# A change to a kernel

A Trainium2 kernel in Tile. Each change is traced through the code before it is run; then its result is given, and at the end why.

## The inputs

From the reference program:

~~~python
kernel_name = 'mk_conv_attn_hybrid_d2_conv_nchw128_f0ea8f'
~~~

The reference program's inputs, by name, type and shape:

~~~text
x: float32 [4, 128, 64, 64]
L0_conv_w_off: float32 [18, 128, 3, 3]
L0_conv_b_off: float32 [18]
L0_conv_w_mask: float32 [9, 128, 3, 3]
L0_conv_b_mask: float32 [9]
L0_conv_weight: float32 [128, 128, 3, 3]
L0_conv_bias: float32 [128]
L1_attn_rx_theta: float32 [8]
L1_attn_ry_theta: float32 [8]
L1_attn_w_comb: float32 [128, 128]
L1_attn_b_comb: float32 [128]
L1_attn_w1: float32 [512, 8]
L1_attn_b1: float32 [512]
L1_attn_w2: float32 [128, 512]
L1_attn_b2: float32 [128]
L1_attn_g1: float32 [128]
L1_attn_beta1: float32 [128]
L1_attn_g2: float32 [128]
L1_attn_beta2: float32 [128]
L1_ffn_router_w: float32 [128, 8]
L1_ffn_router_b: float32 [8]
L1_ffn_expert_w: float32 [8, 128, 128]
L1_ffn_expert_b: float32 [8, 128]
~~~

## The kernel

This version passes the check below. Parts that the changes do not touch are left out, as marked.

~~~python
import math
from contextlib import ExitStack
import concourse.bass as bass
import concourse.tile as tile
from concourse import mybir
from concourse.masks import make_identity
from concourse._compat import with_exitstack
F32 = mybir.dt.float32
I32 = mybir.dt.int32
F32R = mybir.dt.float32r
AF = mybir.ActivationFunctionType
ALU = mybir.AluOpType
AX = mybir.AxisListType
PE = mybir.EngineType.PE
DVE = mybir.EngineType.DVE
PSUM = bass.MemoryType.PSUM
DRAM = bass.MemoryType.DRAM
P = 128
C = 128
HH = 64
WW = 64
NPOS = HH * WW
NBLK = NPOS // P
CH = 512
NCH = NPOS // CH
KK = 9
HEADS = 16
HD = 8
NGRP = 4
FFN = 512
NE = 8
TW = WW + 3
LO = -2.0
HI = HH + 0.5
ROUND = 12582912.0
LAG = 2
SHARE = ((0, 2, 4, 6), (0, 1, 2, 3, 4, 5, 6)) * 2
NKT = 8
NP2 = 8
NV = 4
NF2 = 13
QW = 12
QG = 4 * QW
QR = HEADS * QW + 24
PI2_A = 6.28125
PI2_B = 2.0 * math.pi - PI2_A
SIN = (-0.1666666596354223, 0.00833324210801853, -0.00019822735835019672, 2.6347445557912756e-06)
class Beside:
    STEP = 1.82
    RATE = 0.44
    LATE = 0.50
    def __init__(self):
        self.now = self.credit = self.dve = self.pool = self.bank = 0.0
        self.lock = None
        self.rate = self.RATE
        self.queue = []
    def add(self, name, gen, rank, first=False):
        job = dict(name=name, gen=gen, rank=rank, late=not first, ready=self.now, need=None)
        if self._next(job):
            self.queue.append(job)
            self._sort()
    def _sort(self):
        self.queue.sort(key=lambda j: (j["rank"], j["late"]))
    def _next(self, job):
        job["need"] = next(job["gen"], None)
        return job["need"] is not None
    def _run(self, job):
        pe, dve, lat, hold, _ = job["need"]
        end = self.now
        if pe:
            end = self.now + 0.45 + pe
            self.credit -= pe
        if dve:
            self.dve = max(self.dve, end + (0.2 if pe else 0.0)) + dve
            end = self.dve
        if pe and hold is not None:
            self.bank = end
            self.lock = job if hold else None
        job["ready"] = end + lat if lat >= 0.0 and (pe or lat) else self.now
        self.floor = 0.0
        if not self._next(job):
            self.queue.remove(job)
        job["ready"] = max(job["ready"], self.floor)
    def _fits(self, job, backlog):
        pe, dve, lat, hold, after = job["need"]
        if max(job["ready"], after) > self.now + 0.3:
            return False
        if (dve or not pe) and self.dve - self.now > backlog:
            return False
        return not pe or hold is None or not (
            self.lock not in (None, job) or (self.lock is None and self.bank > self.now + 0.4)
        )
    def step(self, backlog):
        self.now += self.STEP
        self.credit = min(self.credit + self.rate, self.RATE)
        for fills, limit in ((False, min(0.8, backlog)), (True, backlog), (False, backlog)):
            for _ in range(1 if fills else 8):
                job = next(
                    (j for j in self.queue
                     if (j["need"][0] > 0) == fills and self._fits(j, limit)), None
                )
                if job is None or (fills and self.credit - job["need"][0] < -self.LATE):
                    break
                self._run(job)
    def rank(self, name, rank):
        for j in self.queue:
            if j["name"] == name:
                j["rank"] = rank
        self._sort()
    def has(self, name):
        return any(j["name"] == name for j in self.queue)
    def force(self, name):
        job = next(j for j in self.queue if j["name"] == name)
        if self.lock not in (None, job):
            job = self.lock
        pe, dve, lat, hold, after = job["need"]
        self.now = max(self.now, job["ready"], after, self.dve - 2.0, self.bank if pe else 0.0)
        self.credit = 0.0
        self._run(job)
    def gathered(self):
        self.pool = max(self.pool, self.now + 1.0) + 5.2
        return self.pool + 6.0
    def powered(self):
        self.pool = max(self.pool, self.dve + 0.2) + 1.1
        self.floor = self.pool + 0.3
    def drain(self, name=None):
        while True:
            left = [j for j in self.queue if name is None or j["name"] == name]
            if not left:
                return
            job = left[0] if left[0]["need"][3] is None else self.lock or left[0]
            self._run(job)
FREE = -1.0
def need(pe=0.0, dve=0.0, lat=0.0, hold=False, after=0.0):
    return pe, dve, lat, hold, after
def ve(n, ops=1):
    return ops * (0.17 + n / 960.0)
MM256 = 0.44
MM128 = 0.23
def tr(n):
    return 0.13 + 0.115 * n
# ... lines 142 to 164 left out
):
    nc = tc.nc
    NB = x.shape[0]
    xf = x.rearrange("b c h w -> b c (h w)")
    of = out.rearrange("b c h w -> b c (h w)")
    cpool = ctx.enter_context(tc.tile_pool(name="const", bufs=1))
    big = ctx.enter_context(tc.tile_pool(name="big", bufs=1))
    work = ctx.enter_context(tc.tile_pool(name="work", bufs=2))
    dram = ctx.enter_context(tc.tile_pool(name="table", bufs=1, space=DRAM))
    ps_s = ctx.enter_context(tc.tile_pool(name="ps_s", bufs=3, space=PSUM))
    ps_a = ctx.enter_context(tc.tile_pool(name="ps_a", bufs=1, space=PSUM))
    ps_m = ctx.enter_context(tc.tile_pool(name="ps_m", bufs=1, space=PSUM))
    beside = Beside()
    prepared = {}
    progress = {}
    featuring = []
    alone = []
    def misc(name):
        if alone:
            return ps_s.tile([P, 2, 512], F32, tag="sc", name=name)[:, 0, :]
        return ps_m.tile([P, 512], F32, tag="misc", name=name)
    def by_columns(dst, lhsT, rhs, start, stop):
        for c in range(0, P, 32):
            nc.tensor.matmul(
                dst[c : c + 32], lhsT=lhsT[:, c : c + 32], rhs=rhs, start=start, stop=stop
            )
    ident = cpool.tile([P, P], F32, name="ident")
    make_identity(nc, ident)
    expo = cpool.tile([P, 4], F32, name="expo")
    nc.vector.memset(expo, -0.5)
    def load(ap, shape, name):
        t = cpool.tile(shape, F32, name=name)
        nc.scalar.dma_start(out=t, in_=ap)
        return t
    def load_bc(ap, n, name):
        t = cpool.tile([P, n], F32, name=name)
        nc.scalar.dma_start(out=t, in_=ap.to_broadcast([P, n]))
        return t
    gm = load(gmean, [P, P], "gm")
    wom_sb = cpool.tile([P, KK, 32], F32, name="wom_sb")
    nc.vector.memset(wom_sb, 0.0)
    nc.scalar.dma_start(out=wom_sb[:, :, :27], in_=wom)
    bom_sb = cpool.tile([P, 1], F32, name="bom_sb")
# ... lines 208 to 214 left out
    ry_sb = load_bc(ry, HD, "ry_sb")
# ... lines 216 to 218 left out
    vec_sb = cpool.tile([P, 6, C], F32, name="vec_sb")
# ... lines 220 to 222 left out
    rw_sb = cpool.tile([P, 32], F32, name="rw_sb")
# ... lines 224 to 228 left out
    w1_4 = work.tile([32, FFN], F32, tag="f2", name="w1_4", bufs=NF2)
    for i in range(4):
        nc.scalar.dma_start(out=w1_4[HD * i : HD * (i + 1), :], in_=w1)
    is_lo = cpool.tile([32, 1], F32, name="is_lo")
    is_hi = cpool.tile([32, 1], F32, name="is_hi")
    pick = ident[:32, :32].rearrange("p (r l d) -> p l r d", l=2, d=HD)
    nc.vector.tensor_reduce(is_hi, pick[:, 0], AX.XY, ALU.add)
    nc.vector.tensor_reduce(is_lo, pick[:, 1], AX.XY, ALU.add)
    w1_h = work.tile([32, FFN], F32R, tag="f2", name="w1_h", bufs=NF2)
    w1_x = cpool.tile([32, FFN], F32R, name="w1_x")
    nc.vector.tensor_copy(w1_h, w1_4)
    nc.vector.tensor_tensor(w1_4, w1_4, w1_h.bitcast(F32), ALU.subtract)
    nc.vector.tensor_scalar(w1_h, w1_h.bitcast(F32), is_hi, None, ALU.mult)
    nc.vector.scalar_tensor_tensor(w1_x, w1_4, is_lo, w1_h.bitcast(F32), ALU.mult, ALU.add)
    down = cpool.tile([P, NE], F32, name="down")
    for e in range(NE):
        nc.vector.memset(down[:, e : e + 1], float(NE - e))
    def cosine(dst, a, n, r, cost):
        nc.vector.tensor_scalar(n, a, 1.0 / (2.0 * math.pi), ROUND, ALU.mult, ALU.add)
        nc.vector.tensor_scalar(n, n, ROUND, None, ALU.subtract)
        yield need(dve=2 * cost)
        for part in (PI2_A, PI2_B):
            nc.vector.scalar_tensor_tensor(a, n, -part, a, ALU.mult, ALU.add)
        yield need(dve=3 * cost)
        nc.vector.tensor_scalar(n, a, -1.0, -math.pi / 2.0, ALU.mult, ALU.add)
        nc.vector.scalar_tensor_tensor(a, a, -math.pi / 2.0, n, ALU.add, ALU.max)
        yield need(dve=2 * cost)
        nc.vector.tensor_tensor(n, a, a, ALU.mult)
        nc.vector.tensor_scalar(r, n, -SIN[-1], None, ALU.mult)
        yield need(dve=(len(SIN) - 1) * cost)
        for c in SIN[-2::-1]:
            nc.vector.scalar_tensor_tensor(r, r, -c, n, ALU.add, ALU.mult)
        yield need(dve=cost)
        nc.vector.scalar_tensor_tensor(dst, r, -1.0, a, ALU.add, ALU.mult)
    def rsqrt(dst, var, eps, n, tag):
        t = work.tile([P, n], F32, tag=tag, name=tag)
        nc.vector.tensor_scalar(t, var, eps, None, ALU.add)
        nc.gpsimd.tensor_tensor(dst, t, expo[:, :n], ALU.pow)
        beside.powered()
    cry = cpool.tile([P, HD], F32, name="cry")
    cry_n = cpool.tile([P, HD], F32, name="cry_n")
    cry_r = cpool.tile([P, HD], F32, name="cry_r")
    for _ in cosine(cry, ry_sb, cry_n, cry_r, 0.0):
        pass
    NFX = 2
    fxs = []
    for i in range(NFX):
        t = big.tile([P, 4, QR], F32, name=f"fx{i}")
        nc.gpsimd.memset(t, 0.0)
        h = t[:, :, : HEADS * QW].rearrange("p j (h d) -> p j h d", d=QW)
        nc.gpsimd.memset(h[:, :, :, HD : HD + 1], 1.0)
        fxs.append((t, h))
    NTAB = 2
    tabs = []
    zero = work.tile([P, 3, 4 * C], F32, tag="v", name="zero", bufs=NV)[:TW, :2]
    nc.vector.memset(zero, 0.0)
    for i in range(NTAB):
        t = dram.tile([TW * TW, 4 * C], F32, name=f"tab{i}")
        tv = t.rearrange("(y x) c -> y x c", x=TW)
        for s in (0, TW - 2):
            nc.sync.dma_start(out=tv[s : s + 2].rearrange("y x c -> x y c"), in_=zero)
            nc.sync.dma_start(out=tv[2 : TW - 2, s : s + 2, :], in_=zero[: TW - 4])
        tabs.append(t)
    def parked(shape, name, n=2):
        return [
            [dram.tile(shape, F32, name=f"{name}{i}_{c}") for c in range(NCH)] for i in range(n)
        ]
    x2d = parked([P, 4, C], "x2d", NB)
    fqd = parked([NGRP, P, 4, QG + 24], "fqd")
    kTd = parked([P * NGRP, CH], "kTd")
    qTd = parked([P * NGRP, CH], "qTd")
    xtd = parked([P, 4, C], "xtd", NB)
    rdd = parked([HEADS, HD, CH // HD], "rdd", NB)
    atd = parked([NGRP, P, CH], "atd", NB)
    etd = [
        [[dram.tile([P, 4, 4 * P], F32, name=f"etd{g}_{i}_{kt}") for kt in range(4)] for i in range(2)]
        for g in range(NGRP)
    ]
    def group_norm(b, xc, got):
        st = work.tile([P, 8, 6], F32, tag="gn_st", name=f"gn_st{b}")
        for i in range(8):
            yield need(dve=ve(512))
            nc.vector.bn_stats(st[:, i, :], xc[:, 512 * i : 512 * (i + 1)])
        yield need(dve=0.3, lat=0.3)
        mv = work.tile([P, 2], F32, tag="gn_mv", name=f"gn_mv{b}")
        nc.vector.bn_aggr(mv, st)
        yield need(pe=0.31, dve=0.4, lat=0.3)
        pm = misc(f"gn_pm{b}")
        nc.tensor.matmul(pm[:, 0:1], lhsT=gm, rhs=mv[:, 0:1], start=True, stop=True)
        mg = work.tile([P, 1], F32, tag="gn_mg", name=f"gn_mg{b}")
        nc.vector.tensor_copy(mg, pm[:, 0:1])
        d = work.tile([P, 1], F32, tag="gn_d", name=f"gn_d{b}")
        nc.vector.tensor_tensor(d, mv[:, 0:1], mg, ALU.subtract)
        nc.vector.scalar_tensor_tensor(d, d, d, mv[:, 1:2], ALU.mult, ALU.add)
        yield need(pe=0.31, dve=0.2, lat=0.2)
        pv = misc(f"gn_pv{b}")
        nc.tensor.matmul(pv[:, 0:1], lhsT=gm, rhs=d, start=True, stop=True)
        rs = work.tile([P, 1], F32, tag="gn_rs", name=f"gn_rs{b}")
        rsqrt(rs, pv[:, 0:1], 1e-5, 1, "gn_t")
        got.extend((mg, rs))
    def corner_table(b, xc, mg, rs, tab):
        tv = tab.rearrange("(y x) (k c) -> y x k c", x=TW, c=C)
        for ch in range(NBLK // 8):
# ... lines 332 to 334 left out
            tok = work.tile([P, 3, 4 * C], F32, tag="v", name=f"tok{b}_{ch}", bufs=NV)
            tok = tok.rearrange("p k (q c) -> p (k q) c", c=C)[:, :8]
            for i in range(0, 8, 4):
# ... lines 338 to 344 left out
                nc.vector.tensor_copy(
                    tok[:, i : i + 4, :], pt.rearrange("p (i c) -> p i c", c=C)
                )
            for par in range(2):
                for k in range(4):
                    y0 = 16 * ch + par + 2 - k // 2
                    x0 = 2 - k % 2
                    nc.sync.dma_start(
                        out=tv[y0 : y0 + 15 : 2, x0 : x0 + WW, k, :].rearrange("y x c -> x y c"),
                        in_=tok[WW * par : WW * (par + 1)],
                    )
    def offsets(b, xn, idx, wt):
        xn3 = xn.rearrange("p (h w) -> p h w", w=WW)
        HB = NBLK // 2
        for half in range(2):
            blk = slice(HB * half, HB * (half + 1))
            def temp(name, n):
                return work.tile([P, HB, n], F32, tag="p2", name=f"{name}{b}_{half}", bufs=NP2)
# ... lines 363 to 380 left out
            oc = work.tile([P, 512], F32, tag="p2", name=f"oc{b}_{half}", bufs=NP2)
# ... lines 382 to 408 left out
            def of_axis(t, a):
                return t.rearrange("p j (k a) -> p j k a", a=2)[:, :, :, a]
# ... lines 411 to 425 left out
    def deform(b, tab, idx, wt):
        AHEAD = NV - 1
        units = [(j, kg) for j in range(NBLK) for kg in range(3)]
        def gather(j, kg):
            v = work.tile([P, 3, 4 * C], F32, tag="v", name=f"v{b}_{j}_{kg}", bufs=NV)
            for k in range(3):
                kk = 3 * kg + k
                nc.gpsimd.indirect_dma_start(
                    out=v[:, k, :], out_offset=None, in_=tab,
                    in_offset=bass.IndirectOffsetOnAxis(ap=idx[:, j, kk : kk + 1], axis=0),
                )
            return v, beside.gathered()
        def weigh(v, landed, j, kg):
            v4 = v.rearrange("p k (q c) -> p (k q) c", c=C)
            w12 = wt[:, j, 3 * kg : 3 * kg + 3, :].rearrange("p k q -> p (k q)")
            yield need(dve=ve(1536), after=landed)
            nc.vector.tensor_tensor(v4, v4, w12[:, :, None].to_broadcast([P, 12, C]), ALU.mult)
            yield need(dve=ve(768) + ve(384))
            nc.vector.tensor_tensor(v[:, :, : 2 * C], v[:, :, : 2 * C], v[:, :, 2 * C :], ALU.add)
            nc.vector.tensor_tensor(v[:, :, :C], v[:, :, :C], v[:, :, C : 2 * C], ALU.add)
        ahead = [gather(*units[n]) for n in range(AHEAD)]
        yield from weigh(*ahead[0], *units[0])
        for n, (j, kg) in enumerate(units):
# ... lines 449 to 455 left out
            if i == 0 and kg == 0:
                sT = big.tile([P, KK, CH], F32, tag="xs", name=f"sT{b}_{ch}")
                xr = work.tile([P, CH], F32, tag="p2", name=f"xr{b}_{ch}", bufs=NP2)
# ... lines 459 to 485 left out
                nc.tensor.transpose(pt[:, P * k : P * (k + 1)], xr[:, P * k : P * (k + 1)], ident)
            x2 = work.tile([P, 4, C], F32, tag="p2", name=f"x2_{b}_{ch}", bufs=NP2)
            nc.vector.tensor_copy(x2, pt.rearrange("p (i c) -> p i c", c=C))
            nc.sync.dma_start(out=x2d[b][ch], in_=x2)
            mean = work.tile([P, 4], F32, tag="lt_m", name=f"mean{b}_{ch}")
            rstd = work.tile([P, 4], F32, tag="lt_r", name=f"rstd{b}_{ch}")
            if b == 0:
                yield from features(b, ch, x2, mean, rstd)
            else:
                featuring.append(True)
                beside.add("prepare", features(b, ch, x2, mean, rstd), 0.5, True)
    def layer_norm_stats(src, mean, rstd, tag):
        mv = work.tile([P, 4, 2], F32, tag=f"{tag}_mv", name=f"{tag}_mv")
        for i in range(4):
            if i % 2 == 0:
                yield need(dve=2 * (ve(128) + 0.15))
            st = work.tile([P, 6], F32, tag=f"{tag}_st", name=f"{tag}_st", bufs=4)
            nc.vector.bn_stats(st, src[:, i, :])
            nc.vector.bn_aggr(mv[:, i, :], st)
        yield need(dve=0.2, lat=0.2)
        nc.vector.tensor_copy(mean, mv[:, :, 0])
        rsqrt(rstd, mv[:, :, 1], 1e-5, 4, f"{tag}_t")
    def normalized(dst, src, mean, rstd):
        for i in range(4):
            nc.vector.tensor_scalar(
                dst[:, i, :], src[:, i, :], mean[:, i : i + 1], rstd[:, i : i + 1],
                ALU.subtract, ALU.mult,
            )
    def features(b, ch, x2, mean, rstd):
        yield from layer_norm_stats(x2, mean, rstd, "lt")
        def temp(name, shape=(P, 4 * C), dt=F32):
            return work.tile(list(shape), dt, tag="p2", name=f"{name}{b}_{ch}", bufs=NP2)
        fx, f4 = fxs[ch % NFX]
        xt, a, n, r = temp("xt"), temp("ra"), temp("rn"), temp("rr")
        yield need(dve=ve(128, 4))
        normalized(xt.rearrange("p (i c) -> p i c", c=C), x2, mean, rstd)
        nc.sync.dma_start(out=xtd[b][ch].rearrange("p i c -> p (i c)"), in_=xt)
        yield need(dve=ve(512, 2))
        a8 = a.rearrange("p (h d) -> p h d", d=HD)
        x8 = xt.rearrange("p (h d) -> p h d", d=HD)
        nc.vector.tensor_tensor(a8, x8, rx_sb[:, None, :].to_broadcast([P, 64, HD]), ALU.add)
        yield from cosine(a, a, n, r, ve(512))
        c8 = a.rearrange("p (j h d) -> p j h d", j=4, d=HD)
        q8 = n.rearrange("p (j h d) -> p j h d", j=4, d=HD)
        yield need(dve=ve(64, 7))
# ... lines 531 to 533 left out
        yield need(dve=ve(64, 7), lat=0.2)
        nc.vector.tensor_tensor(q8[:, :, :, 1], c8[:, :, :, 0], c8[:, :, :, 1], ALU.mult)
        for d in range(2, HD):
            nc.vector.tensor_tensor(q8[:, :, :, d], q8[:, :, :, d - 1], c8[:, :, :, d], ALU.mult)
        nc.gpsimd.tensor_copy(f4[:, :, :, :HD], q8)
        for g in range(NGRP):
            nc.sync.dma_start(out=fqd[b % 2][ch][g], in_=fx[:, :, QG * g : QG * (g + 1) + 24])
        yield need(pe=tr(4), dve=ve(512, 2))
        pt = misc(f"fT_ps{b}_{ch}")
        for i in range(4):
            nc.tensor.transpose(pt[:, P * i : P * (i + 1)], n[:, P * i : P * (i + 1)], ident)
        hi, lo = temp("hiT"), temp("loT")
        nc.vector.tensor_copy(hi.bitcast(F32R), pt)
        nc.vector.tensor_tensor(lo.bitcast(F32R), pt, hi, ALU.subtract)
        for part, fT in enumerate((hi, lo)):
            kd = kTd[b % 2][ch].rearrange("(h l r d) n -> l r h d n", l=2, r=2, d=HD)
            qd = qTd[b % 2][ch].rearrange("(h r l d) n -> l r h d n", l=2, r=2, d=HD)
            for rep in range(2):
                nc.sync.dma_start(out=kd[part, rep], in_=fT)
                nc.sync.dma_start(out=qd[part, rep], in_=fT)
        prepared[b, ch] = beside.dve + 7.0
        featuring.clear()
    def prepare(b):
        xs = big.tile([P, KK, CH], F32, tag="xs", name=f"xc{b}")
        xc = xs.rearrange("p k n -> p (k n)")[:, :NPOS]
        for i in range(4):
            nc.sync.dma_start(
                out=xc[:, 1024 * i : 1024 * (i + 1)], in_=xf[b, :, 1024 * i : 1024 * (i + 1)]
            )
        tab = tabs[b % NTAB]
        yield need(lat=8.0)
        got = []
        yield from group_norm(b, xc, got)
        yield from corner_table(b, xc, *got, tab)
        idx = work.tile([P, NBLK, KK], I32, tag="idx", name=f"idx{b}", bufs=1)
        wt = work.tile([P, NBLK, KK, 4], F32, tag="wt", name=f"wt{b}", bufs=1)
        yield from offsets(b, xc, idx, wt)
        yield from deform(b, tab, idx, wt)
    def bc4(v):
        return v[:, None, :].to_broadcast([P, 4, C])
    def temp2(name, shape=(P, 4, C)):
        return work.tile(list(shape), F32, tag="f2", name=name, bufs=NF2)
    def transposed(src, tag, got):
        yield need(pe=tr(4), dve=ve(512), lat=0.2)
        pt = misc(f"{tag}_ps")
        for i in range(4):
            nc.tensor.transpose(pt[:, P * i : P * (i + 1)], src[:, i, :], ident)
        t = temp2(f"{tag}T", (P, 512))
        nc.vector.tensor_copy(t, pt)
        got.append(t)
    def attention_out(b, ch, r, aT, a4):
        yield need(dve=ve(512))
        nc.vector.tensor_tensor(r, r, bc4(b_comb), ALU.add)
        yield need(dve=ve(512), lat=0.2)
        nc.vector.tensor_tensor(aT, aT, a4.rearrange("p i c -> p (i c)"), ALU.mult)
        for i in range(4):
            if i % 2 == 0:
                yield need(pe=2 * MM128, dve=ve(512) if i else 0.0, lat=0.0 if i else FREE, hold=not i)
            if i == 0:
                po = misc(f"ao_ps{b}_{ch}")
            by_columns(
                po[:, C * i : C * (i + 1)], aT[:, P * i : P * (i + 1)], wcomb_sb, True, True
            )
        nc.vector.tensor_tensor(r, r, po.rearrange("p (i c) -> p i c", c=C), ALU.add)
        m = work.tile([P, 4], F32, tag="ln_m", name=f"m1{b}_{ch}")
        rs = work.tile([P, 4], F32, tag="ln_r", name=f"r1{b}_{ch}")
        yield from layer_norm_stats(r, m, rs, "ln")
        yield need(dve=ve(128, 4))
        normalized(a4, r, m, rs)
        yield need(dve=ve(512, 2), lat=0.2)
        nc.vector.tensor_tensor(a4, a4, bc4(g1), ALU.mult)
        nc.vector.tensor_tensor(a4, a4, bc4(beta1), ALU.add)
    def feed_forward(b, ch, x4, a4):
        z3 = [
            work.tile([P, 4, HD], F32, tag=f"zf{k}", name=f"zf{k}{b}_{ch}") for k in range(3)
        ]
        zf = z3[0]
        yield need(dve=3 * ve(32))
        nc.vector.tensor_copy(zf, a4[:, :, :HD])
        yield from cosine(zf, *z3, ve(32))
        zx = work.tile([P, 4, 4, HD], F32, tag="zx", name=f"zx{b}_{ch}")
        yield need(dve=ve(32, 4), lat=0.2)
        nc.vector.tensor_tensor(zf, zf, cry[:, None, :].to_broadcast([P, 4, HD]), ALU.mult)
        nc.vector.tensor_copy(zx[:, :, 0, :].bitcast(F32R), zf)
        nc.vector.tensor_tensor(zx[:, :, 2, :].bitcast(F32R), zf, zx[:, :, 0, :], ALU.subtract)
        nc.vector.tensor_copy(zx[:, :, 1::2, :], zx[:, :, 0::2, :])
        yield need(pe=tr(4), dve=ve(512), lat=0.2)
        pz = misc(f"z_ps{b}_{ch}")
        for i in range(4):
            nc.tensor.transpose(
                pz[:32, P * i : P * (i + 1)], zx[:, i].rearrange("p l d -> p (l d)"), ident
            )
        zT = work.tile([32, 512], F32R, tag="f2", name=f"zT{b}_{ch}", bufs=NF2)
        nc.vector.tensor_copy(zT, pz[:32, :])
        hT = []
        for f in range(FFN // P):
            yield need(pe=0.43, dve=ve(512), lat=FREE if f < 3 else 0.2)
            ph = misc(f"h_ps{b}_{ch}_{f}")
            nc.tensor.matmul(ph, lhsT=w1_x[:, P * f : P * (f + 1)], rhs=zT, start=True, stop=True)
            h = temp2(f"h{b}_{ch}_{f}", (P, 512))
            nc.vector.tensor_scalar(h, ph, b1_sb[:, f : f + 1], 0.0, ALU.add, ALU.max)
            hT.append(h)
        yield need(dve=ve(512))
        nc.vector.tensor_tensor(a4, a4, bc4(b2), ALU.add)
        for i in range(4):
            for f in range(FFN // P):
                if f % 2 == 0:
                    last = i == 3 and f == 2
                    yield need(pe=2 * MM128, dve=ve(512) if last else 0.0, lat=0.0 if last else FREE, hold=not last)
                if i == 0 and f == 0:
                    pf = misc(f"f_ps{b}_{ch}")
                by_columns(
                    pf[:, C * i : C * (i + 1)], hT[f][:, P * i : P * (i + 1)], w2_sb[:, f, :],
                    f == 0, f == FFN // P - 1,
                )
        nc.vector.tensor_tensor(a4, a4, pf.rearrange("p (i c) -> p i c", c=C), ALU.add)
        m = work.tile([P, 4], F32, tag="ln_m", name=f"m2{b}_{ch}")
        rs = work.tile([P, 4], F32, tag="ln_r", name=f"r2{b}_{ch}")
        yield from layer_norm_stats(a4, m, rs, "ln")
        yield need(dve=ve(128, 4))
        normalized(a4, a4, m, rs)
        yield need(dve=ve(512, 2))
        nc.vector.tensor_tensor(a4, a4, bc4(g2), ALU.mult)
        nc.vector.tensor_tensor(a4, a4, bc4(beta2), ALU.add)
        yield need(dve=ve(512))
        nc.vector.tensor_tensor(x4, x4, a4, ALU.add)
    def experts(b, ch, x4):
        m = work.tile([P, 4], F32, tag="ln_m", name=f"m3{b}_{ch}")
        rs = work.tile([P, 4], F32, tag="ln_r", name=f"r3{b}_{ch}")
        yield from layer_norm_stats(x4, m, rs, "ln")
        yield need(dve=ve(128, 4), lat=0.2)
        u = temp2(f"u{b}_{ch}")
        normalized(u, x4, m, rs)
        got = []
        yield from transposed(u, f"u{b}_{ch}", got)
        uT = got.pop()
        def small(name, n=NE):
            return work.tile([P, 4, n] if n > 1 else [P, 4], F32, tag=name, name=f"{name}{b}_{ch}")
        def bcx(t):
            return t[:, :, None].to_broadcast([P, 4, NE])
# ... lines 674 to 676 left out
        yield need(pe=MM128, dve=ve(128), lat=0.2)
# ... lines 678 to 683 left out
        lT = work.tile([P, P], F32, tag="lT", name=f"lT{b}_{ch}")
        nc.vector.tensor_copy(lT, pl[:, :P])
        yield need(pe=tr(1), dve=ve(32, 3), lat=2.0)
# ... lines 687 to 708 left out
        yield need(dve=ve(32, 3), lat=0.2)
# ... lines 710 to 712 left out
        yield need(pe=tr(4), dve=ve(512), lat=0.2)
# ... lines 714 to 728 left out
        for i in range(4):
# ... lines 730 to 750 left out
            nc.vector.tensor_tensor(x4[:, i, :], x4[:, i, :], w[:, 0, :], ALU.add)
        got = []
        yield from transposed(x4, f"y{b}_{ch}", got)
        nc.sync.dma_start(out=of[b, :, CH * ch : CH * (ch + 1)], in_=got.pop())
    def finish(b, ch):
        x4 = temp2(f"x4_{b}_{ch}")
        nc.sync.dma_start(out=x4, in_=x2d[b][ch])
        rows = atd[b][ch].rearrange("g (h d) n -> (g h) d n", d=32)
        aT = temp2(f"aT{b}_{ch}", (P, CH))
        nc.sync.dma_start(out=aT, in_=rows[:, :HD])
        rd = work.tile([P, CH // HD], F32, tag="rd", name=f"rd{b}_{ch}")
        nc.sync.dma_start(out=rd, in_=rows[:, HD].rearrange("h (q n) -> h q n", q=HD))
        r = temp2(f"r{b}_{ch}")
        nc.sync.dma_start(out=r, in_=xtd[b][ch])
        yield need(lat=4.0)
        yield need(dve=0.6)
        nc.vector.reciprocal(rd, rd)
        nc.sync.dma_start(out=rdd[b][ch].rearrange("h q n -> (h q) n"), in_=rd)
        a4 = temp2(f"a4_{b}_{ch}")
        nc.sync.dma_start(
            out=a4.rearrange("p i c -> p (i c)"),
            in_=rdd[b][ch].rearrange("h q n -> h (q n)")[:, None, :].to_broadcast([HEADS, HD, CH]),
        )
        yield need(lat=6.0)
        yield from attention_out(b, ch, r, aT, a4)
        yield from feed_forward(b, ch, x4, a4)
        yield from experts(b, ch, x4)
    def park_context(b, g, sc, cu):
        nc.sync.dma_start(out=atd[b][sc][g], in_=cu)
        groups[b, sc] = groups.get((b, sc), 0) + 1
        if groups[b, sc] == NGRP:
            done.append((b, sc))
            if len(active) < 2:
                beside.add("finish", finishing(), 1 + len(active))
    def turn(es, run, t):
        b, g, sc = runs[run][:3]
        c, kt = divmod(t, 4)
        st = work.tile([P, 4, 4, P], F32, tag="st", name=f"st{run}_{t}", bufs=1)
        beside.dve = max(beside.dve, beside.now + 0.9)
        for pr in range(2):
            nc.vector.transpose(
                out=st[:, :, 2 * pr : 2 * pr + 2, :].rearrange("p o h (q j) -> p o (h q) j", j=32),
                in_=es[pr].rearrange("p h (q o i) -> p o (h q) i", o=4, i=32),
            )
            beside.dve += ve(1024)
        turned = etd[g][sc % 2][kt].rearrange("(o i) r x -> r i o x", i=32)
        for r in range(4):
            nc.sync.dma_start(
                out=turned[r], in_=st[32 * r : 32 * (r + 1)].rearrange("p o h x -> p o (h x)")
            )
    def fetch(run, kt):
        e = work.tile([P, 4, 4, P], F32, tag="et", name=f"et{run}_{kt}", bufs=2)
        nc.sync.dma_start(
            out=e.rearrange("p r h x -> p (r h x)"),
            in_=etd[runs[run][1]][takes[run] % 2][kt].rearrange("p r x -> p (r x)"),
        )
        fetched[run, kt] = e, beside.now + 9.0
    def from_turned(run, acc):
        b, g, sc = runs[run][:3]
        qf = keys[b, g, takes[run]][1]
        for kt in range(4):
            e, landed = fetched.pop((run, kt))
            for half in range(2):
                yield need(pe=MM256, hold=None, after=landed)
                for t in (2 * half, 2 * half + 1):
                    for h in range(4):
                        nc.tensor.matmul(
                            acc[32 * h : 32 * (h + 1), P * kt : P * (kt + 1)],
                            lhsT=qf[:, t, QW * h : QW * h + 32],
                            rhs=e[:, :, h, 32 * t : 32 * (t + 1)],
                            start=False, stop=False,
                        )
            if kt + 2 < 4:
                fetch(run, kt + 2)
    keys, queries = {}, {}
    fetched = {}
    groups, done, active = {}, [], []
    def finishing():
        active.append(True)
        while done:
            yield from finish(*done.pop(0))
        active.pop()
    def load_keys(b, g, c):
        k = work.tile([P, CH], F32R, tag="kT", name=f"kT{b}_{g}_{c}", bufs=NKT)
        nc.sync.dma_start(out=k.bitcast(F32), in_=kTd[b % 2][c][P * g : P * (g + 1)])
        q = work.tile([P, 4, QG + 24], F32, tag="qf", name=f"qf{b}_{g}_{c}", bufs=NKT)
        nc.sync.dma_start(out=q, in_=fqd[b % 2][c][g])
        keys[b, g, c] = (k, q)
    def load_queries(run):
        b, g, sc = runs[run][:3]
        if run not in queries and (b, sc) in prepared:
            q = work.tile([P, CH], F32R, tag="qT", name=f"qT{run}", bufs=3)
            nc.sync.dma_start(out=q.bitcast(F32), in_=qTd[b % 2][sc][P * g : P * (g + 1)])
            queries[run] = q
    def scores(run, t):
        b, g = runs[run][:2]
        ps = [
            ps_s.tile([P, 2, 512], F32, tag="sc", name=f"sc{run}_{t}_{pr}") for pr in range(2)
        ]
        kT, qT = keys[b, g, t // 4][0], queries[run]
        for i in range(4):
            h = 32 * i
            nc.tensor.matmul(
                ps[i // 2][:, i % 2, :],
                lhsT=kT[h : h + 32, P * (t % 4) : P * (t % 4 + 1)],
                rhs=qT[h : h + 32, :],
                start=True, stop=True,
            )
        es = []
        for pr in range(2):
            e = work.tile([P, 2, 512], F32, tag="e", name=f"e{run}_{t}_{pr}", bufs=6)
            nc.scalar.activation(e, ps[pr], AF.Exp, scale=1.0 / math.sqrt(HD))
            es.append(e)
        return es
    def context(acc, run, t, es):
        b, g, _, ts, _ = runs[run]
        qf = keys[b, g, t // 4][1]
        for h in range(4):
            nc.tensor.matmul(
                acc[32 * h : 32 * (h + 1), :],
                lhsT=qf[:, t % 4, QW * h : QW * h + 32],
                rhs=es[h // 2][:, h % 2, :],
                start=(t == ts[0]), stop=(t == ts[-1]),
            )
    WHOLE, FIRST, MORE, LAST = range(4)
    every = range(NBLK)
    runs = []
    gives, takes = set(), {}
    for c in range(NCH):
        last = c == NCH - 1
        for sc in range(c):
# ... lines 882 to 890 left out
        for g, sc in order:
# ... lines 892 to 903 left out
    ends = [0]
    for r in runs:
        ends.append(ends[-1] + len(r[3]))
    of_batch = {runs[i][0]: ends[i + 1] for i in range(len(runs))}
    parts = {}
    alone.append(True)
    beside.add("prepare", prepare(0), 2)
    while (0, 0) not in prepared:
        beside.force("prepare")
    alone.clear()
    def at_hand(step):
        run, t = steps[step]
        b, g, sc = runs[run][:3]
        if (b, g) == (0, 0):
            for c in (sc, t // 4):
                if prepared.get((b, c), beside.now + 1.0) > beside.now:
                    return False
                if (b, g, c) not in keys:
                    load_keys(b, g, c)
        load_queries(run)
        return True
    def left(run, c):
        ts = runs[run][3]
        used = [i for i, t in enumerate(ts) if t // 4 == c]
        return used[-1] if used else len(ts) - 6
    es = []
    moved = [0] * len(runs)
    n = issued = begun = 0
    beside.rate = 1.0
    with tc.manual_schedule(engines={PE, DVE}):
        while n < len(steps):
            if issued < len(steps) and issued <= n + LAG and at_hand(issued):
                es.append(scores(*steps[issued]))
                issued += 1
            elif issued <= n:
                if beside.has("prepare"):
                    beside.force("prepare")
                else:
                    beside.now += beside.STEP
                continue
            run, t = steps[n]
            b, g, sc, ts, kind = runs[run]
            following = runs[run + 1] if run + 1 < len(runs) else None
            at = n - ends[run]
            streaming = (b, g) == (0, 0)
# ... lines 949 to 962 left out
            if t == ts[0]:
                acc = ps_a.tile([P, 512], F32, tag="acc", name=f"acc{run}")
# ... lines 965 to 968 left out
            if following:
                if following[0] != b and at == 0:
                    beside.drain("prepare")
                if at == min(4, len(ts) - 1):
                    load_queries(run + 1)
                while following[:2] != (b, g) and moved[run] < NCH and left(run, moved[run]) <= at:
                    load_keys(*following[:2], moved[run])
                    moved[run] += 1
                if run + 1 in takes and at == len(ts) - 5:
                    fetch(run + 1, 0)
                    fetch(run + 1, 1)
# ... lines 980 to 993 left out
            else:
                cu = work.tile([P, 512], F32, tag="cu", name=f"cu{run}")
                if kind == LAST:
                    nc.vector.tensor_tensor(cu, parts.pop(sc), acc, ALU.add)
                else:
                    nc.vector.tensor_copy(cu, acc)
                park_context(b, g, sc, cu)
    alone.append(True)
    beside.drain()
def host_layout(i):
    import numpy as np
    def a(name):
        return np.asarray(i[name])
    def taps(w):
        return w.transpose(1, 2, 3, 0).reshape(C, KK, -1)
    def row(name):
        return a(name).reshape(1, -1)
    pos = np.arange(NPOS)
    tap = np.arange(KK)
    gy = (pos // WW - 1)[:, None] + (tap // 3)[None, :]
    gx = (pos % WW - 1)[:, None] + (tap % 3)[None, :]
    grid = np.stack([gy, gx], -1).reshape(NBLK, P, 18).transpose(1, 0, 2).astype(np.float32)
    ch = np.arange(C)
    gmean = (0.25 * (ch[:, None] // 4 == ch[None, :] // 4)).astype(np.float32)
    v = {
        "x": a("x"),
        "wom": np.concatenate([taps(a("L0_conv_w_off")), taps(a("L0_conv_w_mask"))], axis=2),
        "bom": np.concatenate([row("L0_conv_b_off"), row("L0_conv_b_mask")], axis=1).T,
        "wconv": taps(a("L0_conv_weight")),
        "bconv": row("L0_conv_bias"),
        "rx": row("L1_attn_rx_theta"),
        "ry": row("L1_attn_ry_theta"),
        "wcomb": a("L1_attn_w_comb").T,
        "w1": a("L1_attn_w1").T,
        "b1": a("L1_attn_b1").reshape(FFN // P, P).T,
        "w2": a("L1_attn_w2").T.reshape(FFN // P, P, C).transpose(1, 0, 2),
        "vecs": np.concatenate(
            [
                row("L1_attn_b_comb"), row("L1_attn_g1"), row("L1_attn_beta1"),
                row("L1_attn_b2"), row("L1_attn_g2"), row("L1_attn_beta2"),
            ],
            axis=0,
        ),
        "rw": a("L1_ffn_router_w"),
        "rb": row("L1_ffn_router_b"),
        "ew": a("L1_ffn_expert_w").transpose(1, 0, 2),
        "eb": a("L1_ffn_expert_b"),
        "grid": grid,
        "gmean": gmean,
    }
    return {k: np.ascontiguousarray(t) for k, t in v.items()}
def kernel(**inputs):
# ... lines 1046 to 1051 left out
    for name, t in host_layout(inputs).items():
        arrays[f"in_{name}_dram"] = t
        args.append(
            nc.dram_tensor(
# ... lines 1056 to 1059 left out
    args.append(nc.dram_tensor("out_0_dram", shape, F32, kind="ExternalOutput").ap())
# ... lines 1061 to 1065 left out
~~~

## The check

Each version is built for the chip and then run in the instruction-level simulator with its race detector on. The run must end, and the outputs must be finite and agree with the reference within bounds. A version can fail by a data race, a semaphore race, a deadlock, NaN or inf, wrong values, a read of memory that it has not written, or a refusal by the build. The simulator fills memory that was never written with NaN and refuses most reads of bytes that still belong to an earlier tile. Tile gives a tile its slot at its first write; tiles of one tag take their slots in the order in which the code first writes them, while other ready work may be reordered; a deadlock over slots is found when the kernel is built. The race detector takes semaphore waits and drains, with what follows from them, as order. Queue order serves between TensorE's matmuls and transposes, except in the row-tile case below; on another engine it does not order a compute instruction's write after an earlier compute instruction's read, whatever the distance. It also counts as data races, when nothing orders them, two engines on one PSUM bank and 32-partition quadrant, reads included; two matmuls from different row tiles of one tiling mode into one bank and quadrant; and two Pool instructions in which different Q7 cores both read or both write the same 16 partitions, the cores being counted from each operand's start partition. A wait on an engine's compute instruction covers its earlier compute instructions. Most reads of SBUF or PSUM bytes last written under another tensor's name are refused, padding included.

## Change 1, to the kernel above

~~~diff
--- before.py
+++ after.py
@@ -13,6 +13,8 @@
 AX = mybir.AxisListType
 PE = mybir.EngineType.PE
 DVE = mybir.EngineType.DVE
+SP = mybir.EngineType.SP
+POOL = mybir.EngineType.Pool
 PSUM = bass.MemoryType.PSUM
 DRAM = bass.MemoryType.DRAM
 P = 128
@@ -54,6 +56,16 @@
         self.lock = None
         self.rate = self.RATE
         self.queue = []
+        self.deferred = []
+    def later(self, when, emit):
+        self.deferred.append((when, emit))
+    def flush(self, until=None):
+        while self.deferred:
+            due = min(self.deferred, key=lambda d: d[0])
+            if until is not None and due[0] > until:
+                return
+            self.deferred.remove(due)
+            due[1]()
     def add(self, name, gen, rank, first=False):
         job = dict(name=name, gen=gen, rank=rank, late=not first, ready=self.now, need=None)
         if self._next(job):
@@ -92,6 +104,7 @@
         )
     def step(self, backlog):
         self.now += self.STEP
+        self.flush(self.now)
         self.credit = min(self.credit + self.rate, self.RATE)
         for fills, limit in ((False, min(0.8, backlog)), (True, backlog), (False, backlog)):
             for _ in range(1 if fills else 8):
@@ -116,6 +129,7 @@
         pe, dve, lat, hold, after = job["need"]
         self.now = max(self.now, job["ready"], after, self.dve - 2.0, self.bank if pe else 0.0)
         self.credit = 0.0
+        self.flush(self.now)
         self._run(job)
     def gathered(self):
         self.pool = max(self.pool, self.now + 1.0) + 5.2
@@ -125,6 +139,7 @@
         self.floor = self.pool + 0.3
     def drain(self, name=None):
         while True:
+            self.flush()
             left = [j for j in self.queue if name is None or j["name"] == name]
             if not left:
                 return
@@ -232,14 +247,8 @@
     is_lo = cpool.tile([32, 1], F32, name="is_lo")
     is_hi = cpool.tile([32, 1], F32, name="is_hi")
     pick = ident[:32, :32].rearrange("p (r l d) -> p l r d", l=2, d=HD)
-    nc.vector.tensor_reduce(is_hi, pick[:, 0], AX.XY, ALU.add)
-    nc.vector.tensor_reduce(is_lo, pick[:, 1], AX.XY, ALU.add)
     w1_h = work.tile([32, FFN], F32R, tag="f2", name="w1_h", bufs=NF2)
     w1_x = cpool.tile([32, FFN], F32R, name="w1_x")
-    nc.vector.tensor_copy(w1_h, w1_4)
-    nc.vector.tensor_tensor(w1_4, w1_4, w1_h.bitcast(F32), ALU.subtract)
-    nc.vector.tensor_scalar(w1_h, w1_h.bitcast(F32), is_hi, None, ALU.mult)
-    nc.vector.scalar_tensor_tensor(w1_x, w1_4, is_lo, w1_h.bitcast(F32), ALU.mult, ALU.add)
     down = cpool.tile([P, NE], F32, name="down")
     for e in range(NE):
         nc.vector.memset(down[:, e : e + 1], float(NE - e))
@@ -263,13 +272,22 @@
     def rsqrt(dst, var, eps, n, tag):
         t = work.tile([P, n], F32, tag=tag, name=tag)
         nc.vector.tensor_scalar(t, var, eps, None, ALU.add)
-        nc.gpsimd.tensor_tensor(dst, t, expo[:, :n], ALU.pow)
+        beside.later(
+            beside.dve, lambda: nc.gpsimd.tensor_tensor(dst, t, expo[:, :n], ALU.pow)
+        )
         beside.powered()
     cry = cpool.tile([P, HD], F32, name="cry")
     cry_n = cpool.tile([P, HD], F32, name="cry_n")
     cry_r = cpool.tile([P, HD], F32, name="cry_r")
-    for _ in cosine(cry, ry_sb, cry_n, cry_r, 0.0):
-        pass
+    def settle():
+        nc.vector.tensor_reduce(is_hi, pick[:, 0], AX.XY, ALU.add)
+        nc.vector.tensor_reduce(is_lo, pick[:, 1], AX.XY, ALU.add)
+        nc.vector.tensor_copy(w1_h, w1_4)
+        nc.vector.tensor_tensor(w1_4, w1_4, w1_h.bitcast(F32), ALU.subtract)
+        nc.vector.tensor_scalar(w1_h, w1_h.bitcast(F32), is_hi, None, ALU.mult)
+        nc.vector.scalar_tensor_tensor(w1_x, w1_4, is_lo, w1_h.bitcast(F32), ALU.mult, ALU.add)
+        for _ in cosine(cry, ry_sb, cry_n, cry_r, 0.0):
+            pass
     NFX = 2
     fxs = []
     for i in range(NFX):
@@ -279,16 +297,14 @@
         nc.gpsimd.memset(h[:, :, :, HD : HD + 1], 1.0)
         fxs.append((t, h))
     NTAB = 2
-    tabs = []
+    tabs = [dram.tile([TW * TW, 4 * C], F32, name=f"tab{i}") for i in range(NTAB)]
     zero = work.tile([P, 3, 4 * C], F32, tag="v", name="zero", bufs=NV)[:TW, :2]
-    nc.vector.memset(zero, 0.0)
-    for i in range(NTAB):
-        t = dram.tile([TW * TW, 4 * C], F32, name=f"tab{i}")
-        tv = t.rearrange("(y x) c -> y x c", x=TW)
+    nc.gpsimd.memset(zero, 0.0)
+    def borders(tab):
+        tv = tab.rearrange("(y x) c -> y x c", x=TW)
         for s in (0, TW - 2):
             nc.sync.dma_start(out=tv[s : s + 2].rearrange("y x c -> x y c"), in_=zero)
             nc.sync.dma_start(out=tv[2 : TW - 2, s : s + 2, :], in_=zero[: TW - 4])
-        tabs.append(t)
     def parked(shape, name, n=2):
         return [
             [dram.tile(shape, F32, name=f"{name}{i}_{c}") for c in range(NCH)] for i in range(n)
@@ -345,14 +361,17 @@
                 nc.vector.tensor_copy(
                     tok[:, i : i + 4, :], pt.rearrange("p (i c) -> p i c", c=C)
                 )
-            for par in range(2):
-                for k in range(4):
-                    y0 = 16 * ch + par + 2 - k // 2
-                    x0 = 2 - k % 2
-                    nc.sync.dma_start(
-                        out=tv[y0 : y0 + 15 : 2, x0 : x0 + WW, k, :].rearrange("y x c -> x y c"),
-                        in_=tok[WW * par : WW * (par + 1)],
-                    )
+            def put(ch=ch, tok=tok):
+                for par in range(2):
+                    for k in range(4):
+                        y0 = 16 * ch + par + 2 - k // 2
+                        x0 = 2 - k % 2
+                        queue = nc.scalar if b == 0 and k % 2 else nc.sync
+                        queue.dma_start(
+                            out=tv[y0 : y0 + 15 : 2, x0 : x0 + WW, k].rearrange("y x c -> x y c"),
+                            in_=tok[WW * par : WW * (par + 1)],
+                        )
+            beside.later(beside.dve, put)
     def offsets(b, xn, idx, wt):
         xn3 = xn.rearrange("p (h w) -> p h w", w=WW)
         HB = NBLK // 2
@@ -486,7 +505,7 @@
                 nc.tensor.transpose(pt[:, P * k : P * (k + 1)], xr[:, P * k : P * (k + 1)], ident)
             x2 = work.tile([P, 4, C], F32, tag="p2", name=f"x2_{b}_{ch}", bufs=NP2)
             nc.vector.tensor_copy(x2, pt.rearrange("p (i c) -> p i c", c=C))
-            nc.sync.dma_start(out=x2d[b][ch], in_=x2)
+            beside.later(beside.dve, lambda x2=x2, ch=ch: nc.sync.dma_start(out=x2d[b][ch], in_=x2))
             mean = work.tile([P, 4], F32, tag="lt_m", name=f"mean{b}_{ch}")
             rstd = work.tile([P, 4], F32, tag="lt_r", name=f"rstd{b}_{ch}")
             if b == 0:
@@ -519,7 +538,10 @@
         xt, a, n, r = temp("xt"), temp("ra"), temp("rn"), temp("rr")
         yield need(dve=ve(128, 4))
         normalized(xt.rearrange("p (i c) -> p i c", c=C), x2, mean, rstd)
-        nc.sync.dma_start(out=xtd[b][ch].rearrange("p i c -> p (i c)"), in_=xt)
+        beside.later(
+            beside.dve,
+            lambda: nc.sync.dma_start(out=xtd[b][ch].rearrange("p i c -> p (i c)"), in_=xt),
+        )
         yield need(dve=ve(512, 2))
         a8 = a.rearrange("p (h d) -> p h d", d=HD)
         x8 = xt.rearrange("p (h d) -> p h d", d=HD)
@@ -535,9 +557,11 @@
         nc.vector.tensor_tensor(q8[:, :, :, 1], c8[:, :, :, 0], c8[:, :, :, 1], ALU.mult)
         for d in range(2, HD):
             nc.vector.tensor_tensor(q8[:, :, :, d], q8[:, :, :, d - 1], c8[:, :, :, d], ALU.mult)
-        nc.gpsimd.tensor_copy(f4[:, :, :, :HD], q8)
-        for g in range(NGRP):
-            nc.sync.dma_start(out=fqd[b % 2][ch][g], in_=fx[:, :, QG * g : QG * (g + 1) + 24])
+        beside.later(beside.dve, lambda: nc.gpsimd.tensor_copy(f4[:, :, :, :HD], q8))
+        def put_values():
+            for g in range(NGRP):
+                nc.sync.dma_start(out=fqd[b % 2][ch][g], in_=fx[:, :, QG * g : QG * (g + 1) + 24])
+        beside.later(beside.dve + 2.0, put_values)
         yield need(pe=tr(4), dve=ve(512, 2))
         pt = misc(f"fT_ps{b}_{ch}")
         for i in range(4):
@@ -545,12 +569,14 @@
         hi, lo = temp("hiT"), temp("loT")
         nc.vector.tensor_copy(hi.bitcast(F32R), pt)
         nc.vector.tensor_tensor(lo.bitcast(F32R), pt, hi, ALU.subtract)
-        for part, fT in enumerate((hi, lo)):
+        def put(part, fT):
             kd = kTd[b % 2][ch].rearrange("(h l r d) n -> l r h d n", l=2, r=2, d=HD)
             qd = qTd[b % 2][ch].rearrange("(h r l d) n -> l r h d n", l=2, r=2, d=HD)
             for rep in range(2):
                 nc.sync.dma_start(out=kd[part, rep], in_=fT)
                 nc.sync.dma_start(out=qd[part, rep], in_=fT)
+        beside.later(beside.dve - ve(512), lambda: put(0, hi))
+        beside.later(beside.dve, lambda: put(1, lo))
         prepared[b, ch] = beside.dve + 7.0
         featuring.clear()
     def prepare(b):
@@ -561,6 +587,9 @@
                 out=xc[:, 1024 * i : 1024 * (i + 1)], in_=xf[b, :, 1024 * i : 1024 * (i + 1)]
             )
         tab = tabs[b % NTAB]
+        if b == 0:
+            for t in tabs:
+                borders(t)
         yield need(lat=8.0)
         got = []
         yield from group_norm(b, xc, got)
@@ -568,6 +597,8 @@
         idx = work.tile([P, NBLK, KK], I32, tag="idx", name=f"idx{b}", bufs=1)
         wt = work.tile([P, NBLK, KK, 4], F32, tag="wt", name=f"wt{b}", bufs=1)
         yield from offsets(b, xc, idx, wt)
+        if b == 0:
+            settle()
         yield from deform(b, tab, idx, wt)
     def bc4(v):
         return v[:, None, :].to_broadcast([P, 4, C])
@@ -751,7 +782,11 @@
             nc.vector.tensor_tensor(x4[:, i, :], x4[:, i, :], w[:, 0, :], ALU.add)
         got = []
         yield from transposed(x4, f"y{b}_{ch}", got)
-        nc.sync.dma_start(out=of[b, :, CH * ch : CH * (ch + 1)], in_=got.pop())
+        y = got.pop()
+        beside.later(
+            beside.dve,
+            lambda: nc.sync.dma_start(out=of[b, :, CH * ch : CH * (ch + 1)], in_=y),
+        )
     def finish(b, ch):
         x4 = temp2(f"x4_{b}_{ch}")
         nc.sync.dma_start(out=x4, in_=x2d[b][ch])
@@ -763,25 +798,28 @@
         r = temp2(f"r{b}_{ch}")
         nc.sync.dma_start(out=r, in_=xtd[b][ch])
         yield need(lat=4.0)
-        yield need(dve=0.6)
+        yield need(dve=0.6, lat=0.1)
         nc.vector.reciprocal(rd, rd)
+        yield need(lat=3.5)
         nc.sync.dma_start(out=rdd[b][ch].rearrange("h q n -> (h q) n"), in_=rd)
+        yield need(lat=6.0)
         a4 = temp2(f"a4_{b}_{ch}")
         nc.sync.dma_start(
             out=a4.rearrange("p i c -> p (i c)"),
             in_=rdd[b][ch].rearrange("h q n -> h (q n)")[:, None, :].to_broadcast([HEADS, HD, CH]),
         )
-        yield need(lat=6.0)
         yield from attention_out(b, ch, r, aT, a4)
         yield from feed_forward(b, ch, x4, a4)
         yield from experts(b, ch, x4)
     def park_context(b, g, sc, cu):
-        nc.sync.dma_start(out=atd[b][sc][g], in_=cu)
-        groups[b, sc] = groups.get((b, sc), 0) + 1
-        if groups[b, sc] == NGRP:
-            done.append((b, sc))
-            if len(active) < 2:
-                beside.add("finish", finishing(), 1 + len(active))
+        def put():
+            nc.sync.dma_start(out=atd[b][sc][g], in_=cu)
+            groups[b, sc] = groups.get((b, sc), 0) + 1
+            if groups[b, sc] == NGRP:
+                done.append((b, sc))
+                if len(active) < 2:
+                    beside.add("finish", finishing(), 1 + len(active))
+        beside.later(beside.dve, put)
     def turn(es, run, t):
         b, g, sc = runs[run][:3]
         c, kt = divmod(t, 4)
@@ -794,17 +832,23 @@
             )
             beside.dve += ve(1024)
         turned = etd[g][sc % 2][kt].rearrange("(o i) r x -> r i o x", i=32)
-        for r in range(4):
-            nc.sync.dma_start(
-                out=turned[r], in_=st[32 * r : 32 * (r + 1)].rearrange("p o h x -> p o (h x)")
-            )
+        def put():
+            for r in range(4):
+                nc.sync.dma_start(
+                    out=turned[r], in_=st[32 * r : 32 * (r + 1)].rearrange("p o h x -> p o (h x)")
+                )
+            turning.discard((g, sc % 2, kt))
+        turning.add((g, sc % 2, kt))
+        beside.later(beside.dve, put)
     def fetch(run, kt):
+        if (runs[run][1], takes[run] % 2, kt) in turning:
+            beside.flush()
         e = work.tile([P, 4, 4, P], F32, tag="et", name=f"et{run}_{kt}", bufs=2)
         nc.sync.dma_start(
             out=e.rearrange("p r h x -> p (r h x)"),
             in_=etd[runs[run][1]][takes[run] % 2][kt].rearrange("p r x -> p (r x)"),
         )
-        fetched[run, kt] = e, beside.now + 9.0
+        fetched[run, kt] = e, beside.now + 12.0
     def from_turned(run, acc):
         b, g, sc = runs[run][:3]
         qf = keys[b, g, takes[run]][1]
@@ -823,6 +867,7 @@
             if kt + 2 < 4:
                 fetch(run, kt + 2)
     keys, queries = {}, {}
+    turning = set()
     fetched = {}
     groups, done, active = {}, [], []
     def finishing():
@@ -906,11 +951,6 @@
         ends.append(ends[-1] + len(r[3]))
     of_batch = {runs[i][0]: ends[i + 1] for i in range(len(runs))}
     parts = {}
-    alone.append(True)
-    beside.add("prepare", prepare(0), 2)
-    while (0, 0) not in prepared:
-        beside.force("prepare")
-    alone.clear()
     def at_hand(step):
         run, t = steps[step]
         b, g, sc = runs[run][:3]
@@ -930,7 +970,13 @@
     moved = [0] * len(runs)
     n = issued = begun = 0
     beside.rate = 1.0
-    with tc.manual_schedule(engines={PE, DVE}):
+    with tc.manual_schedule(engines={PE, DVE, SP, POOL}):
+        alone.append(True)
+        beside.add("prepare", prepare(0), 2)
+        while (0, 0) not in prepared:
+            beside.force("prepare")
+        beside.flush()
+        alone.clear()
         while n < len(steps):
             if issued < len(steps) and issued <= n + LAG and at_hand(issued):
                 es.append(scores(*steps[issued]))
@@ -940,6 +986,7 @@
                     beside.force("prepare")
                 else:
                     beside.now += beside.STEP
+                    beside.flush(beside.now)
                 continue
             run, t = steps[n]
             b, g, sc, ts, kind = runs[run]
@@ -972,7 +1019,10 @@
                 if at == min(4, len(ts) - 1):
                     load_queries(run + 1)
                 while following[:2] != (b, g) and moved[run] < NCH and left(run, moved[run]) <= at:
-                    load_keys(*following[:2], moved[run])
+                    beside.later(
+                        beside.now + 1.2 * beside.STEP,
+                        lambda k=(*following[:2], moved[run]): load_keys(*k),
+                    )
                     moved[run] += 1
                 if run + 1 in takes and at == len(ts) - 5:
                     fetch(run + 1, 0)
@@ -998,8 +1048,8 @@
                 else:
                     nc.vector.tensor_copy(cu, acc)
                 park_context(b, g, sc, cu)
-    alone.append(True)
-    beside.drain()
+        alone.append(True)
+        beside.drain()
 def host_layout(i):
     import numpy as np
     def a(name):
~~~

### Trace

1. The hunks in order.
 - `SP`, `POOL` names; `Beside` gains `deferred`, `later`, `flush`, called from `step`, `force`, `drain`.
 - The w1 split and the `cosine` of `cry` move into `settle()`, called before `deform` of batch 0 (tag "f2", `w1_x`, `cry`).
 - `rsqrt` defers its Pool `pow`.
 - `zero` (tag "v") is set on Pool; the border stores move into `prepare(0)`.
 - Deferred: tok stores (half on the ACT queue for batch 0), x2d, xtd, the f4 copy, fqd, kTd/qTd, output, atd, etd, `load_keys`.
 - `finish`: other yields around rdd. `fetch`: `turning` guard, 12.0 for 9.0.
 - The opening `prepare(0)` and the final drain move inside `manual_schedule`, which now covers SP and POOL.

2. `flush` order. It picks the smallest `when`, removes it, emits, and stops above `until`. Callbacks may call `beside.add` (atd); `add` appends and sorts, and `_run` only does `queue.remove(job)`, so re-entry is harmless. Every change of `now` is followed by a flush: `step`, `force`, and the `+= STEP` branch. `drain` flushes on every trip, including the one that finds `left` empty, so the last output store is emitted.

3. Is `rstd` read in the trace before its deferred `pow` is traced? `later(beside.dve, ...)` has `when = dve`. `powered()` gives `floor = max(pool, dve+0.2)+1.1+0.3`, at least dve+1.6, and `_run` applies it to `ready`. `_fits` admits at `ready <= now+0.3`, so `now >= dve+1.3`, and the flush at the top of that step has emitted it. Within the same step the preceding need charged DVE time, hence dve >= now and the job does not fit. `force` raises `now` to `ready` and flushes before `_run`. In `features`, `attention_out`, `feed_forward` and `experts` a yield stands between the statistics and `normalized`. For `corner_table` lines 332 to 334 are left out; the floor in `powered` only makes sense with a yield there, but it is not seen.

4. Closures. `rsqrt` captures per-call `dst, t, n`; `put(ch=ch, tok=tok)` and `lambda x2=x2, ch=ch` bind loop values; `k=(*following[:2], moved[run])` is evaluated before `moved[run] += 1`. In `features` the names `xt, fx, f4, q8, hi, lo` are assigned once per generator. `y` is taken out before its lambda. None goes stale.

5. DRAM readers against deferred writers.
 - tab: the last tok stores have `when` at the end of the corner table; gathers are traced only after `offsets`. `force` gives `now >= dve-2.0`, and `offsets` spans two halves of many DVE operations, though most of its lines are left out.
 - kTd, fqd: batch 0 group 0 waits for `prepared = dve+7.0 <= now`; the stores are due at dve or, for fqd, at an earlier dve plus 2.0.
 - qTd: `load_queries` tests only `(b, sc) in prepared`, without the time. Could it run with the store pending? At chunk c=1 the first run has sc=0 and its scores already needed chunk 1 by time, so the load for sc=1 at `at == min(4, 3)` comes after the flush; c=7 goes the same way, on the reading that `for sc in range(c)` precedes sc=c. Batch 1 comes after `drain("prepare")`, which flushes.
 - atd: `groups` is counted inside `put`, so `finish` reads after four stores.
 - etd: `turning` holds the key until `put`; `fetch` flushes if it is set.

6. `load_keys` is late by 1.2·1.82 = 2.18, two steps. Scores are issued up to 2 ahead. With an unused chunk, `left` is len-6, so emission falls at about len-4, before the next run's first scores at iteration len-2. With 32 steps chunk 0 is released at at=3, emitted near 5; chunk 7 at 31 and needed near 58. The key exists in time, so far as the run order (lines 882 to 903 left out) is chunk-ascending.

7. SP now keeps code order: can its head wait on something behind it? Take `st`, bufs=1. Turn t at now=0 puts dve at 0.9 + 2·1.24 = 3.4; a turn one step later, at 1.82, would be traced before the store of t. DVE would then wait for the slot, whose release is the store of t on SP. That store needs only DVE work already ahead. An SP instruction between them would have to need DVE work after turn t+1; deferred ones are sorted by DVE time, and the rdd store now follows `reciprocal` by `lat=0.1` and `lat=3.5`, by which time the st store is out. A PE route through the misc bank is bounded by `bank <= now+0.4`, with bank past dve of turn t+1. This is acyclic.

8. Other SP slot waits. "f2" has 13 slots: a new `finish` loads x4, aT, r before the deferred output store of the old one; 3 loads + y + the old x4 + 7 in the other job = 12, with hidden expert tiles not counted. "et", bufs=2: kt 0 and 1 are fetched 5 steps ahead, landing at 12.0, about 2 steps into the run; kt 2 and 3 follow 12 later, near step 10, before the next `len-5`. "kT"/"qf", 8 slots: chunk 6 reload of a taking run is emitted near step 25, after its last fetch. "xs", bufs=1: batch 1 loads follow batch 0's last sT reads.

9. Pool order. A gather three units ahead takes the v slot of a unit whose readers should already be traced (lines 449 to 455 left out); a `pow` behind it needs only earlier DVE work. The f4 copy precedes the fqd store by 2.0, and fx is reused two chunks later. `zero` starts at partition 0, is written by Pool in SBUF, which the engine can reach, and its border readers are traced at the first `_next`; the fourth tok or an earlier one waits for them by slot.

10. `settle` precedes every reader: `w1_x` and `cry` are first read in `feed_forward`. w1_4 is loaded before and its slot kept until the subtraction. The DMA guidance of the Trainium skill lets ACT issue ordinary copies through hardware descriptors, so `nc.scalar` for the tok stores is legal; dropping the trailing `:` in `x0 + WW, k]` leaves the same three axes. Those copies complete in no fixed order, as the same guidance warns, but their destinations differ per k and the gathers wait on tracked completion.

11. Weighing. No printed line leads to a failure. The riskiest new access is the `rstd` read after a deferred `pow`, closed by `self.floor = self.pool + 0.3` with the flush in `step` and `force`; the riskiest structure is the in-order SP queue with slot waits, where a build deadlock would show first if a hidden tile count upset step 8. The forecast is a pass.

Verdict before the run: it passes the check (chance of passing: 71 in 100).

### Result

The version passed the check.

## Why change 1 passed

A near version produced NaN or inf:

~~~text
NonfiniteError: kTd0_7_211 has 65536 nan elements, 100%
~~~

From that version to this one:

~~~diff
--- before.py
+++ after.py
@@ -987,4 +987,5 @@
                 else:
                     beside.now += beside.STEP
+                    beside.flush(beside.now)
                 continue
             run, t = steps[n]
~~~

It holds because trace order of store and load is kept by a flush. `load_keys` reads `kTd`; its stores are now deferred: `beside.later(beside.dve - ve(512), lambda: put(0, hi))` and `beside.later(beside.dve, lambda: put(1, lo))`. `at_hand` lets batch 0, group 0 load once `prepared[b, ch] = beside.dve + 7.0` is no later than `now`. The test is about modelled time, so it means "stored" only if every advance of `now` also emits what is due.

For chunk 7 the likely path is this: features ends, the "prepare" job leaves the queue, `beside.has("prepare")` is false, and only `beside.now += beside.STEP` runs, with no `step` or `force`. Without the next line, `now` passes dve+7.0 while both puts stay queued, and the load is traced before any store. The near run shows that: `kTd0_7_211`, 65536 NaN elements, 100%. That is one group's slice, P × CH = 128 × 512, with neither half written. Earlier chunks still had a job to `force`, which flushes. `beside.flush(beside.now)` emits both, due at dve or sooner.

The rule comes from the code and the message: a load traced ahead of its tile's first store reads unwritten DRAM. The kernel before the change stored inline.

On a chip. No chip run of this version is shown, and a pass in the simulator leaves that open.

The trace in hindsight. The forecast was right. Steps 2 and 5 decided it: the flush in "the `+= STEP` branch", and stores due at dve against dve+7.0. Step 11 ranked the `rstd` read first; the near run points at `kTd`.

Step 10 is false: "its slot kept until the subtraction". `scalar_tensor_tensor(w1_x, w1_4, is_lo, ...)` reads `w1_4` after that.

Step 7 is false: "needs only DVE work already ahead". The store overwrites `etd[g][sc % 2][kt]`, so where that tile is reused it also follows its earlier `fetch`. Two more of its clauses are false. The rdd store does not follow `reciprocal` by `lat=3.5`: `_run` advances the generator at once, so the store is traced when `need(lat=3.5)` runs, after `lat=0.1` alone, and the 3.5 stands between the store and the `a4` load. Nor are all deferred ones "sorted by DVE time": `load_keys` is due at `beside.now + 1.2 * beside.STEP`.

The pass settles for this build the slot deadlock doubts of steps 7 to 9. Steps 3, 5, 6, 8 and 9 leaned on left-out lines.

To carry over. When stores are deferred to a modelled time and loads are gated on that same clock, check that every line advancing the clock also flushes, above all the idle branch taken after the last job has left the queue.
